# A change to a kernel

A Trainium2 kernel in Tile for eight cores. Each change is traced through the code before it is run; then its result is given, and at the end why.

## The inputs

From the reference program:

~~~python
kernel_name = 'mk_prb_d1_jaxref_r4_5e4d83'
~~~

The reference program's inputs, by name, type and shape, before any split over the cores:

~~~text
L0_attn_x: bfloat16 [2, 1024, 512]
L0_attn_Wq: bfloat16 [512, 512]
L0_attn_Wk: bfloat16 [512, 512]
L0_attn_Wv: bfloat16 [512, 512]
L0_attn_Wg: bfloat16 [512, 512]
L0_attn_Wo: bfloat16 [512, 512]
L0_attn_gamma: bfloat16 [512]
L0_attn_beta: bfloat16 [512]
L0_ffn_up_kernel: bfloat16 [512, 2048]
L0_ffn_up_bias: bfloat16 [2048]
L0_ffn_down_kernel: bfloat16 [2048, 512]
L0_ffn_down_bias: bfloat16 [512]
~~~

## The kernel

This version passes the check below. Parts that the changes do not touch are left out, as marked.

~~~python
import concourse.bass as bass
import concourse.tile as tile
from concourse import mybir
BF = mybir.dt.bfloat16
F32 = mybir.dt.float32
I16 = mybir.dt.int16
A = mybir.AluOpType
ACT = mybir.ActivationFunctionType
X = mybir.AxisListType.X
D = 512
EPS = 1e-5
_CORES8 = ("core_a", "core_b", "hbm")
def input_shard_spec():
    head = (("core_b", "hbm"), None)
    return {
        "L0_attn_Wq": head,
        "L0_attn_Wk": head,
        "L0_attn_Wv": head,
        "L0_attn_Wg": head,
        "L0_ffn_up_kernel": (None, _CORES8),
        "L0_ffn_down_kernel": (_CORES8, None),
    }
def kernel(tc: tile.TileContext, ins: dict, outs: list) -> None:
# ... lines 24 to 26 left out
    V, S, P, T = nc.vector, nc.scalar, nc.gpsimd, nc.tensor
# ... lines 28 to 31 left out
    ):
        def mk(shape, dt, name):
            return sb.tile(shape, dt, name=name)
        wup = mk([128, 8, 1024], BF, "wup")
        wdn = mk([128, 2, 8, 512], BF, "wdn")
        yr = mk([128, 8, 128], BF, "yr")
# ... lines 38 to 42 left out
        ) as cc:
# ... lines 44 to 49 left out
            for nm in ("g", "v", "k", "q"):
                wn[nm] = mk([128, 512], BF, "wn_" + nm)
            def load_w(eng, nm):
                eng.dma_start(out=wn[nm][:], in_=ins["L0_attn_W" + nm][:, :])
            xb = mk([128, 8, 512], BF, "xb")
            def load_x(n0, n1):
                nc.sync.dma_start(
                    out=xb[:, n0:n1, :],
                    in_=x[bass.ds(bidx, 1), 128 * n0:128 * n1, :].rearrange("o (n p) d -> p (o n) d", p=128),
                )
# ... lines 60 to 84 left out
            L = mk([128, 4, 32], BF, "Lmat")
# ... lines 86 to 101 left out
            H = mk([128, 8], BF, "Hmat")
# ... lines 103 to 105 left out
            P.affine_select(out=H[:], in_=H[:], compare_op=A.is_ge, fill=0.0, base=15,
                            pattern=[[16, 8]], channel_multiplier=-1)
            cm = mk([128, 4, 32], I16, "cmask")
            P.memset(cm[:], 1)
            cmask = mk([128, 8, 32], I16, "cmask8")
            for g in range(4):
                P.affine_select(out=cm[32 * g:32 * g + 32, 0, :], in_=cm[32 * g:32 * g + 32, 0, :],
                                compare_op=A.is_ge, fill=0, base=0, pattern=[[1, 32]], channel_multiplier=-1)
            V.tensor_copy(cmask[:], cm[:, 0:1, :].to_broadcast([128, 8, 32]))
            onesm = mk([128, 128], BF, "onesm")
            P.memset(onesm[:], 1.0)
            Asb = []
            for h in range(4):
                a = mk([128, 8, 32], BF, f"A{h}")
                P.memset(a[:], 0.0)
                Asb.append(a)
            nhalf = mk([128, 2], F32, "nhalf")
            P.memset(nhalf[:], -0.5)
            sel = mk([3, 128], BF, "sel")
# ... lines 125 to 129 left out
            dd1 = mk([128, 32, 16], F32, "dd1")
            M0 = mk([128, 32, 17], F32, "M0")
            M1 = mk([128, 32, 4, 4], F32, "M1")
            P.memset(dd0[:, :, 16:17], 0.0)
            P.memset(dd1[:, :, 15:16], 0.0)
            P.memset(M0[:, :, 16:17], 0.0)
            def quant(pq, wt, G, tag):
                am = mk([128, G, 4], F32, tag + "am")
                V.tensor_reduce(out=am[:], in_=pq, axis=X, op=A.max, apply_absolute_value=True)
                yield
                ab = mk([128, G, 4], BF, tag + "ab")
                V.tensor_scalar(out=ab[:], in0=am[:], scalar1=1e-30, scalar2=None, op0=A.max)
                yield
                sc4 = mk([128, G, 4], BF, tag + "sc4")
                V.tensor_scalar(out=sc4[:].bitcast(I16), in0=ab[:].bitcast(I16), scalar1=0x7F80, scalar2=None,
                                op0=A.bitwise_and)
                yield
                inv = mk([128, G, 4], BF, tag + "inv")
                V.tensor_scalar(out=inv[:].bitcast(I16), in0=sc4[:].bitcast(I16), scalar1=-1, scalar2=0x7F00 + 0x100,
                                op0=A.mult, op1=A.add)
                yield
                def over_rows(t):
                    return t[:].unsqueeze(2).to_broadcast([128, G, 32, 4])
                xs = mk([128, G, 32, 4], BF, tag + "xs")
                V.tensor_tensor(out=xs[:], in0=wt, in1=over_rows(inv), op=A.mult)
                yield
                pe = mk([128, G, 32, 4], BF, tag + "pe")
                V.tensor_scalar(out=pe[:].bitcast(I16), in0=xs[:].bitcast(I16), scalar1=0x7F80, scalar2=None,
                                op0=A.bitwise_and)
                yield
                V.tensor_scalar(out=xs[:].bitcast(I16), in0=xs[:].bitcast(I16), scalar1=1, scalar2=None,
                                op0=A.bitwise_or)
                yield
                V.tensor_scalar(out=pe[:], in0=pe[:], scalar1=1.0, scalar2=96.0, op0=A.max, op1=A.mult)
                yield
                V.tensor_tensor(out=xs[:], in0=xs[:], in1=pe[:], op=A.add)
                yield
                V.tensor_tensor(out=xs[:], in0=xs[:], in1=pe[:], op=A.subtract)
                yield
                V.tensor_scalar(out=xs[:], in0=xs[:], scalar1=6.0, scalar2=-6.0, op0=A.min, op1=A.max)
                yield
                sc = mk([128, G, 4], BF, tag + "sc")
                V.tensor_scalar(out=sc[:], in0=sc4[:], scalar1=0.25, scalar2=None, op0=A.mult)
                yield
                qf = mk([128, G, 128], BF, tag + "qf")
                V.tensor_tensor(out=qf[:].rearrange("p g (j b) -> p g j b", j=32), in0=xs[:],
                                in1=over_rows(sc), op=A.mult)
                yield qf
            def steps(g, n):
                for _ in range(n):
                    r = next(g)
                return r
            def evac(eng, out, in_):
                if eng is S:
                    S.copy(out=out, in_=in_)
                else:
                    eng.tensor_copy(out, in_)
# ... lines 187 to 204 left out
            psum = {}
            def w_mean(nm):
                junk = mk([128, 512], BF, "junk" + nm)
                sm = mk([128, 1], F32, "wsum" + nm)
                S.activation(out=junk[:], in_=wn[nm][:], func=ACT.Copy, accum_out=sm[:])
                mean[nm] = mk([128, 1], BF, "wnm" + nm)
                P.tensor_scalar(out=mean[nm][:], in0=sm[:], scalar1=-1.0 / D, scalar2=None, op0=A.mult)
            def w_transpose(nm):
                p_w = pw.tile([128, 4, 128], F32, name="p_w", tag="w")
                for kt in range(4):
                    T.matmul(p_w[:, kt, :], lhsT=wn[nm][:, 128 * kt:128 * kt + 128], rhs=ident[:], start=True, stop=False)
                    T.matmul(p_w[:, kt, :], lhsT=mean[nm][:].to_broadcast([128, 128]), rhs=ident[:], start=False, stop=True)
                psum["w" + nm] = p_w
            def w_evac(nm):
                S.activation(out=wT[:, :, wT_at[nm], :], in_=psum["w" + nm][:], func=ACT.Copy,
                             scale=-1.0 if nm == "g" else 1.0)
            def x_transpose(n):
                p_x = pt.tile([128, 4, 128], BF, name="p_x", tag="tr")
                for kt in range(4):
                    T.transpose(p_x[:, kt, :], xb[:, n, 128 * kt:128 * kt + 128], ident[:])
                psum["x", n] = p_x
            def x_evac(n, eng):
                evac(eng, xT[:, :, 128 * n:128 * n + 128], psum["x", n][:])
            def gram(n0):
                p_gm = pw.tile([128, 2, 129], F32, name="p_gm", tag="w")
                for i in range(2):
                    n = n0 + i
                    for kt in range(4):
                        xs = xT[:, kt, 128 * n:128 * n + 128]
                        T.matmul(p_gm[:, i, 0:128], lhsT=xs, rhs=xs, start=kt == 0, stop=kt == 3)
                    for kt in range(4):
                        xs = xT[:, kt, 128 * n:128 * n + 128]
                        T.matmul(p_gm[:, i, 128:129], lhsT=xs, rhs=onesm[:, 0:1], start=kt == 0, stop=kt == 3)
                psum["gm", n0] = p_gm
            def gram_read(n0):
                p_gm = psum["gm", n0]
                for i in range(2):
                    n = n0 + i
                    dj = mk([128, 128], F32, f"dj{n}")
                    V.scalar_tensor_tensor(out=dj[:], in0=p_gm[:, i, 0:128], scalar=1.0 / D, in1=ident[:],
                                           op0=A.mult, op1=A.mult, accum_out=ss[:, n:n + 1])
                V.tensor_copy(sx[:, n0:n0 + 2], p_gm[:, :, 128])
            def halves(hf):
                return slice(512 * hf, 512 * hf + 512), slice(4 * hf, 4 * hf + 4)
            def rstd(hf):
                _, n4 = halves(hf)
                V.scalar_tensor_tensor(out=m2[:, n4], in0=sx[:, n4], scalar=1.0 / (D * D), in1=sx[:, n4],
                                       op0=A.mult, op1=A.mult)
                V.scalar_tensor_tensor(out=ss[:, n4], in0=ss[:, n4], scalar=EPS, in1=m2[:, n4], op0=A.add,
                                       op1=A.subtract)
                lv = mk([128, 4], F32, f"lv{hf}")
                S.activation(out=lv[:], in_=ss[:, n4], func=ACT.Ln)
                S.activation(out=rs[:, n4], in_=lv[:], func=ACT.Exp, scale=-0.5)
                V.scalar_tensor_tensor(out=rs2[:, n4], in0=rs[:, n4], scalar=32.0 ** -0.5, in1=rs[:, n4],
                                       op0=A.mult, op1=A.mult)
            def vg(n):
                p_vg = pm.tile([128, 256], F32, name="p_vg", tag="mm")
                for kt in range(4):
                    T.matmul(p_vg[:], lhsT=xT[:, kt, 128 * n:128 * n + 128],
                             rhs=wT[:, kt, 2:4, :].rearrange("p a b -> p (a b)"), start=kt == 0, stop=kt == 3)
                psum["vg", n] = p_vg
            def vg_read(n, eng):
                p_vg = psum["vg", n]
                S.activation(out=ez[:, n, :], in_=p_vg[:, 128:256], func=ACT.Exp, scale=rs[:, n:n + 1])
                if eng is S:
                    S.activation(out=vt[:, n, :], in_=p_vg[:, 0:128], func=ACT.Copy, scale=rs2[:, n:n + 1])
                else:
                    eng.tensor_scalar(out=vt[:, n, :], in0=p_vg[:, 0:128], scalar1=rs2[:, n:n + 1], scalar2=None,
                                      op0=A.mult)
            def gate(hf):
                _, n4 = halves(hf)
                V.tensor_scalar(out=ez[:, n4, :], in0=ez[:, n4, :], scalar1=1e18, scalar2=None, op0=A.min)
                S.activation(out=gt[:, n4, :], in_=ez[:, n4, :], func=ACT.Ln, bias=1.0)
            def decay(hf):
                p_b = pm.tile([128, 512], F32, name="p_b", tag="mm")
                for i in range(4):
                    T.matmul(p_b[:, 128 * i:128 * i + 128], lhsT=gt[:, 4 * hf + i, :],
                             rhs=L[:].rearrange("p a b -> p (a b)"), start=True, stop=True)
                p_h = pm.tile([128, 4, 8], F32, name="p_h", tag="mm")
                for i in range(4):
                    T.matmul(p_h[:, i, :], lhsT=gt[:, 4 * hf + i, :], rhs=H[:], start=True, stop=True)
                psum["b", hf] = p_b
                psum["h", hf] = p_h
            def decay_read(hf):
                sl, _ = halves(hf)
                S.activation(out=en[:, sl], in_=psum["b", hf][:], func=ACT.Exp, scale=1.0)
                S.activation(out=ep[:, sl], in_=psum["b", hf][:], func=ACT.Exp, scale=-1.0)
                V.tensor_copy(hs[:, 32 * hf:32 * hf + 32], psum["h", hf][:].rearrange("p a b -> p (a b)"))
            def qk(nm, hf):
                sl, _ = halves(hf)
                p_qk = pw.tile([128, 512], F32, name="p_qk", tag="w")
                for kt in range(4):
                    T.matmul(p_qk[:], lhsT=wT[:, kt, wT_at[nm], :], rhs=xT[:, kt, sl], start=kt == 0, stop=kt == 3)
                psum[nm, hf] = p_qk
            def qk_read(nm, hf):
                sl, _ = halves(hf)
                dst, e = (k1, en) if nm == "k" else (q1, ep)
                V.scalar_tensor_tensor(out=dst[:, sl], in0=e[:, sl], scalar=1e30, in1=psum[nm, hf][:],
                                       op0=A.min, op1=A.mult)
            def k_transpose(hf):
                p_kt = pt.tile([128, 4, 128], BF, name="p_kt", tag="tr")
                for i in range(4):
                    n = 4 * hf + i
                    T.transpose(p_kt[:, i, :], k1[:, 128 * n:128 * n + 128], ident[:])
                psum["kt", hf] = p_kt
            def k_evac(hf):
                _, n4 = halves(hf)
                S.copy(out=kt_[:, n4, :], in_=psum["kt", hf][:])
# ... lines 313 to 315 left out
            xnT = mk([128, 4, 256], BF, "xnT")
            def own_stats():
                for t in range(2):
                    st = mk([128, 6], F32, f"sto{t}")
                    V.bn_stats(out=st[:], in_=xo[:, t, :])
                    V.bn_aggr(out=mvo[:, t, :], in_=st[:])
                veo = mk([128, 2], F32, "veo")
                V.tensor_scalar(out=veo[:], in0=mvo[:, :, 1], scalar1=EPS, scalar2=None, op0=A.add)
                P.tensor_tensor(out=rso[:], in0=veo[:], in1=nhalf[:], op=A.pow)
                P.tensor_tensor(out=r2[:], in0=rso[:], in1=rso[:], op=A.mult)
            xn = [mk([128, 4, 32, 4], BF, f"xn{t}") for t in range(2)]
            def own_norm(t):
                V.tensor_scalar(out=xn[t][:], in0=xo[:, t, :].rearrange("p (k b j) -> p k j b", j=32, b=4),
                                scalar1=mvo[:, t, 0:1], scalar2=rso[:, t:t + 1], op0=A.subtract, op1=A.mult)
            def own_transpose(t):
                p_x = pt.tile([128, 4, 128], BF, name="p_xn", tag="tr")
                for i in range(4):
                    T.transpose(p_x[:, i, :], xn[t][:, i].rearrange("p a b -> p (a b)"), ident[:])
                psum["xn", t] = p_x
            def own_evac(t, eng):
                evac(eng, xnT[:, :, 128 * t:128 * t + 128], psum["xn", t][:])
            ub = mk([128, 16], F32, "ub")
# ... lines 338 to 342 left out
            def vectors():
                V.tensor_copy(ubp[:], ubr[:].rearrange("p (h b j) -> p h j b", j=32, b=4))
                p_g = pt.tile([128, 24], BF, name="p_g", tag="tr")
                for fh in range(2):
                    T.transpose(p_g[:, 8 * fh:8 * fh + 8], ubp[:, fh].rearrange("p a b -> p (a b)"), ident[0:8, 0:8])
                T.transpose(p_g[:, 16:24], gbr[:], ident[0:8, 0:8])
                V.tensor_copy(ub[:], p_g[:, 0:16])
                V.tensor_copy(gf[:], p_g[:, 16:20])
                V.tensor_copy(gb[:].rearrange("p c t -> p t c"), p_g[:, 16:24].rearrange("p (t c) -> p t c", t=2))
            def wo_transpose(ot):
                p_w = pt.tile([128, 4, 128], BF, name="p_wo", tag="tr")
                for ct in range(4):
                    T.transpose(p_w[:, ct, :], wo_n[:, ot, 128 * ct:128 * ct + 128], ident[:])
                psum["wo", ot] = p_w
            def wo_evac(ot, eng):
                evac(eng, woT[:, :, 128 * ot:128 * ot + 128], psum["wo", ot][:])
            def wo_gamma():
                for ct in range(4):
                    V.tensor_scalar(out=wgT[:, ct, :], in0=woT[:, ct, :], scalar1=gf[:, ct:ct + 1], scalar2=None,
                                    op0=A.mult)
            def wo_rows():
                p_c = pm.tile([2, 512], F32, name="p_c", tag="mm")
                for ct in range(4):
                    T.matmul(p_c[:], lhsT=gb[:, ct, :], rhs=woT[:, ct, :], start=ct == 0, stop=ct == 3)
                V.tensor_copy(cb[0:2, :], p_c[:])
            hT = mk([128, 16, 256], BF, "hT")
            def up(ft):
                r, fh = ft // 2, ft % 2
                p_u = pm.tile([128, 256], F32, name="p_u", tag="mm")
                for i in range(4):
                    o = i * 256 + fh * 128
                    T.matmul(p_u[:], lhsT=wup[:, r, o:o + 128], rhs=xnT[:, i, :], start=i == 0, stop=i == 3)
                S.activation(out=hT[:, ft, :], in_=p_u[:], func=ACT.Gelu_apprx_tanh,
                             bias=ub[:, 8 * fh + r:8 * fh + r + 1])
            with tc.manual_schedule(engines={mybir.EngineType.PE, mybir.EngineType.DVE, mybir.EngineType.Activation}):
                with tc.psum_pool(name="pw", bufs=2) as pw, tc.psum_pool(name="pq", bufs=2) as pq:
                    wt_up = mk([128, 8, 32, 4], BF, "wt_up")
                    p_up = pq.tile([128, 8, 128], BF, name="p_up", tag="q")
                    up_src = p_up[:].rearrange("p g (b j) -> p g b j", j=32)
                    for nh in range(2):
                        for kt in range(4):
                            T.transpose(p_up[:, 4 * nh + kt, :], up_n[:, kt, 128 * nh:128 * nh + 128], ident[:])
                        g4 = slice(4 * nh, 4 * nh + 4)
                        S.copy(out=wt_up[:, g4].rearrange("p g j b -> p g b j"), in_=up_src[:, g4])
                    qu = quant(up_src, wt_up[:], 8, "u")
                    w_mean("g")
                    w_mean("v")
                    x_transpose(0)
                    x_transpose(1)
                    steps(qu, 4)
                    x_evac(0, V)
                    x_evac(1, S)
                    w_transpose("g")
                    w_transpose("v")
                    w_evac("g")
                    w_mean("k")
                    w_evac("v")
                    w_mean("q")
                    steps(qu, 2)
                    x_transpose(2)
                    x_transpose(3)
                    x_evac(2, V)
                    x_evac(3, S)
                    steps(qu, 2)
                    w_transpose("k")
                    w_evac("k")
                    gram(0)
                    x_transpose(4)
                    x_transpose(5)
                    w_transpose("q")
                    steps(qu, 2)
                    x_evac(4, V)
                    x_evac(5, S)
                    w_evac("q")
                    steps(qu, 2)
                    gram_read(0)
                    gram(2)
                    x_transpose(6)
                    x_transpose(7)
                    x_evac(6, V)
                    x_evac(7, S)
                    u_qf = steps(qu, 1)
                    gram_read(2)
                    rstd(0)
                    vg(0)
                    vg(1)
                    pb_up = pq.tile([128, 4, 256], BF, name="pb_up", tag="q")
                    for kt in range(4):
                        for nh in range(2):
                            T.transpose(pb_up[:, kt, 128 * nh:128 * nh + 128], u_qf[:, 4 * nh + kt, :], ident[:])
                    upq = mk([128, 4, 2, 32, 4], BF, "upq")
                    pbv = pb_up[:].rearrange("p i (h b j) -> p i h j b", j=32, h=2)
                    for i in range(4):
                        evac(V if i % 2 else S, upq[:, i], pbv[:, i])
                    inc_u = cc.remote_dma_broadcast_einops(
                        wup[:], upq[:].rearrange("p i h j b -> p (i h j b)"), remote_sem=cc.sems[0],
                        repeat="R p c -> S p R c")
                    cc.wait_inc(cc.sems[0], inc_u, acquire=[wup[:]])
                    gram(4)
                    gram(6)
                    wt_dn = mk([128, 8, 32, 4], BF, "wt_dn")
                    p_dn = pq.tile([128, 8, 128], BF, name="p_dn", tag="q")
                    dn_src = p_dn[:].rearrange("p g (b j) -> p g b j", j=32)
                    for dq in range(4):
                        for fh in range(2):
                            T.transpose(p_dn[:, 2 * dq + fh, :], dn_n[:, fh, 128 * dq:128 * dq + 128], ident[:])
                    qd = [quant(dn_src[:, 4 * ch:4 * ch + 4], wt_dn[:, 4 * ch:4 * ch + 4], 4, f"d{ch}") for ch in range(2)]
                    for n in range(2):
                        vg_read(n, V)
                    gram_read(4)
                    gram_read(6)
                    rstd(1)
                    qk("k", 0)
                    vg(2)
                    vg(3)
                    for n in range(2, 4):
                        vg_read(n, V)
                    qk("q", 0)
                    gate(0)
                    steps(qd[0], 4)
                    decay(0)
                    decay_read(0)
                    own_stats()
                    vg(4)
                    vg(5)
                    vg_read(4, S)
                    vg_read(5, S)
                    qk_read("k", 0)
                    for ch in range(2):
                        S.copy(out=wt_dn[:, 4 * ch:4 * ch + 4].rearrange("p g j b -> p g b j"),
                               in_=dn_src[:, 4 * ch:4 * ch + 4])
                    qk_read("q", 0)
                    vg(6)
                    vg(7)
                    k_transpose(0)
                    vg_read(6, V)
                    vg_read(7, V)
                    k_evac(0)
                    gate(1)
                    own_norm(0)
                    own_norm(1)
                    steps(qd[1], 4)
                    decay(1)
                    decay_read(1)
                    qk("k", 1)
                    qk("q", 1)
                    dd = mk([128, 32], F32, "dd")
                    hv = hs[:].rearrange("p (c t) -> p c t", t=2)
                    ds = mk([128, 31], F32, "dsum")
                    V.tensor_tensor(out=ds[:], in0=hv[:, 0:31, 1], in1=hv[:, 1:32, 0], op=A.add)
                    S.activation(out=dd[:, 0:31], in_=ds[:], func=ACT.Exp, scale=-1.0)
                    P.tensor_copy(dd0[:, :, 0:16], dd[:, 0:16].unsqueeze(1).to_broadcast([128, 32, 16]))
                    P.tensor_copy(dd1[:, :, 0:15], dd[:, 16:31].unsqueeze(1).to_broadcast([128, 32, 15]))
                    qk_read("k", 1)
                    qk_read("q", 1)
                    own_transpose(0)
                    own_transpose(1)
                    own_evac(0, S)
                    own_evac(1, V)
                    k_transpose(1)
                    k_evac(1)
                    vectors()
                with tc.psum_pool(name="pg", bufs=1) as pg:
                    GL = pg.tile([128, 4, 2, 8, 32], F32, name="GL")
                    for c in range(32):
                        n, s = c // 4, c % 4
                        for h in range(4):
                            hp = slice(32 * h, 32 * h + 32)
                            cs = slice(32 * c, 32 * c + 32)
                            T.matmul(GL[32 * s:32 * s + 32, h, 0, n, :], lhsT=k1[hp, cs], rhs=q1[hp, cs],
                                     start=True, stop=True)
                    for c in range(32):
                        n, s = c // 4, c % 4
                        sp = slice(32 * s, 32 * s + 32)
                        for h in range(4):
                            hp = slice(32 * h, 32 * h + 32)
                            T.matmul(GL[hp, s, 1, n, :], lhsT=kt_[sp, n, hp], rhs=vt[sp, n, hp], start=True, stop=True)
                    for q in range(4):
                        o0 = M0[:, :, 0:16].rearrange("p v (n s) -> p v n s", s=4)[:, :, :, q].rearrange("p v n -> p n v")
                        evac(V if q % 2 else S, o0, GL[:, q, 1, 0:4])
                    for q in range(4):
                        evac(V if q % 2 else S, M1[:, :, :, q].rearrange("p v n -> p n v"), GL[:, q, 1, 4:8])
                    for h in range(4):
                        V.copy_predicated(Asb[h][:], cmask[:], GL[:, h, 0])
                    up(0)
                    up(1)
                    T0 = mk([128, 32, 17], BF, "T0")
                    T1 = mk([128, 32, 16], BF, "T1")
                    V.tensor_tensor_scan(out=T0[:].rearrange("p a b -> p (a b)"),
                                         data0=M0[:].rearrange("p a b -> p (a b)"),
                                         data1=dd0[:].rearrange("p a b -> p (a b)"), initial=0.0, op0=A.add, op1=A.mult)
                    V.tensor_tensor(out=M1[:, :, 0, 0], in0=M1[:, :, 0, 0], in1=T0[:, :, 15], op=A.add)
                    V.tensor_tensor_scan(out=T1[:].rearrange("p a b -> p (a b)"),
                                         data0=M1[:].rearrange("p a b c -> p (a b c)"),
                                         data1=dd1[:].rearrange("p a b -> p (a b)"), initial=0.0, op0=A.add, op1=A.mult)
                    for c in range(32):
                        n, s = c // 4, c % 4
                        sp = slice(32 * s, 32 * s + 32)
                        for h in range(4):
                            hp = slice(32 * h, 32 * h + 32)
                            T.matmul(GL[hp, s, 0, n, :], lhsT=vt[sp, n, hp], rhs=Asb[h][sp, n, :], start=n == 0, stop=False)
                    p_k = pt.tile([1, 1], F32, name="p_k", tag="tr")
                    tc.keep_in_program_order(
                        T.matmul(p_k[:], lhsT=onesm[:, 0:1], rhs=onesm[:, 0:1], start=True, stop=True))
                    mark = mk([1, 1], F32, "mark")
                    marked = S.copy(out=mark[:], in_=p_k[:])
                    up(2)
                    up(3)
                    for c in range(1, 32):
                        n, s = c // 4, c % 4
                        cs = slice(32 * c, 32 * c + 32)
                        for h in range(4):
                            hp = slice(32 * h, 32 * h + 32)
                            m = T.matmul(GL[hp, s, 0, n, :],
                                         lhsT=T0[hp, :, c - 1] if c < 17 else T1[hp, :, c - 17],
                                         rhs=q1[hp, cs], start=False, stop=n == 7)
                            if c <= 4:
                                tc.add_manual_dep(m.ins, marked.ins.name, mybir.DependencyInfo(
                                    mybir.DependencyClass.Sync, mybir.DependencyReason.DATA),
                                    reason="row tiles of one bank in turn")
                    steps(qd[0], 8)
                    d_qf = [steps(qd[0], 1), None]
                    y = mk([128, 8, 4, 32], BF, "y")
                    for s in range(4):
                        evac(V if s % 2 else S, y[:, :, s, :], GL[:, s, 0])
                inc_y = cc.remote_dma_broadcast_einops(yr[:], y[:].rearrange("p n s t -> p (n s t)"),
                                                       remote_sem=cc.sems[3], rearrange="R p (S t) -> S p R t")
                cc.wait_inc(cc.sems[3], inc_y, acquire=[yr[:]])
                with tc.psum_pool(name="po", bufs=1) as po:
                    dnq = [mk([128, 512], BF, f"dnq{ch}") for ch in range(2)]
                    inc_d = [None, None]
                    def dn_send(ch):
                        pb = pt.tile([128, 2, 256], BF, name="pb_dn", tag="tr")
                        for fh in range(2):
                            for dq in range(2):
                                T.transpose(pb[:, fh, 128 * dq:128 * dq + 128], d_qf[ch][:, 2 * dq + fh, :], ident[:])
                        S.copy(out=dnq[ch][:], in_=pb[:].rearrange("p a b -> p (a b)"))
                        inc_d[ch] = cc.remote_dma_broadcast_einops(wdn[:, ch], dnq[ch][:], remote_sem=cc.sems[1 + ch],
                                                                   repeat="R p c -> S p R c")
                    dn_send(0)
# ... lines 583 to 596 left out
                    p_m = pt.tile([1, 256], F32, name="p_m", tag="tr")
                    p_s = pt.tile([128, 2, 2], F32, name="p_s", tag="tr")
# ... lines 599 to 620 left out
                    for t in range(2):
                        p_o = po.tile([128, 512], F32, name=f"p_o{t}")
# ... lines 623 to 628 left out
                    p_d = [po.tile([128, 512], F32, name=f"p_d{t}") for t in range(2)]
                    for ch in range(2):
                        cc.wait_inc(cc.sems[1 + ch], inc_d[ch], acquire=[wdn[:, ch]])
                        cs = slice(256 * ch, 256 * ch + 256)
                        for t in range(2):
# ... lines 634 to 641 left out
                            inc_o = cc.remote_dma_broadcast_einops(gath[:, :, t, cs], res[:, t, cs],
                                                                   remote_sem=cc.sems[4 + k], repeat="R p c -> S p R c")
                            cc.wait_inc(cc.sems[4 + k], inc_o, acquire=[gath[:, :, t, cs]])
                            nc.sync.dma_start(out=out[t, :, cs].rearrange("(r p) d -> p r d", p=128),
                                              in_=gath[:, :, t, cs])
~~~

## The check

Each version is built for the chip and then run in the instruction-level simulator with its race detector on. The run must end, and the outputs must be finite and agree with the reference within bounds. A version can fail by a data race, a semaphore race, a deadlock, NaN or inf, wrong values, a read of memory that it has not written, or a refusal by the build. The simulator fills memory that was never written with NaN and refuses most reads of bytes that still belong to an earlier tile. Tile gives a tile its slot at its first write; tiles of one tag take their slots in the order in which the code first writes them, while other ready work may be reordered; a deadlock over slots is found when the kernel is built.

## Change 1, to the kernel above

~~~diff
--- before.py
+++ after.py
@@ -114,11 +114,8 @@
             V.tensor_copy(cmask[:], cm[:, 0:1, :].to_broadcast([128, 8, 32]))
             onesm = mk([128, 128], BF, "onesm")
             P.memset(onesm[:], 1.0)
-            Asb = []
-            for h in range(4):
-                a = mk([128, 8, 32], BF, f"A{h}")
-                P.memset(a[:], 0.0)
-                Asb.append(a)
+            Asb = mk([128, 4, 8, 32], BF, "Asb")
+            P.memset(Asb[:], 0.0)
             nhalf = mk([128, 2], F32, "nhalf")
             P.memset(nhalf[:], -0.5)
             sel = mk([3, 128], BF, "sel")
@@ -135,8 +132,10 @@
             P.memset(M0[:, :, 16:17], 0.0)
             def quant(pq, wt, G, tag):
                 am = mk([128, G, 4], F32, tag + "am")
-                V.tensor_reduce(out=am[:], in_=pq, axis=X, op=A.max, apply_absolute_value=True)
-                yield
+                g = G // len(pq)
+                for k, part in enumerate(pq):
+                    V.tensor_reduce(out=am[:, g * k:g * k + g], in_=part, axis=X, op=A.max, apply_absolute_value=True)
+                    yield
                 ab = mk([128, G, 4], BF, tag + "ab")
                 V.tensor_scalar(out=ab[:], in0=am[:], scalar1=1e-30, scalar2=None, op0=A.max)
                 yield
@@ -228,22 +227,20 @@
             def gram(n0):
                 p_gm = pw.tile([128, 2, 129], F32, name="p_gm", tag="w")
                 for i in range(2):
-                    n = n0 + i
                     for kt in range(4):
-                        xs = xT[:, kt, 128 * n:128 * n + 128]
+                        xs = xT[:, kt, 128 * (n0 + i):128 * (n0 + i) + 128]
                         T.matmul(p_gm[:, i, 0:128], lhsT=xs, rhs=xs, start=kt == 0, stop=kt == 3)
                     for kt in range(4):
-                        xs = xT[:, kt, 128 * n:128 * n + 128]
+                        xs = xT[:, kt, 128 * (n0 + i):128 * (n0 + i) + 128]
                         T.matmul(p_gm[:, i, 128:129], lhsT=xs, rhs=onesm[:, 0:1], start=kt == 0, stop=kt == 3)
                 psum["gm", n0] = p_gm
             def gram_read(n0):
-                p_gm = psum["gm", n0]
                 for i in range(2):
                     n = n0 + i
                     dj = mk([128, 128], F32, f"dj{n}")
-                    V.scalar_tensor_tensor(out=dj[:], in0=p_gm[:, i, 0:128], scalar=1.0 / D, in1=ident[:],
+                    V.scalar_tensor_tensor(out=dj[:], in0=psum["gm", n0][:, i, 0:128], scalar=1.0 / D, in1=ident[:],
                                            op0=A.mult, op1=A.mult, accum_out=ss[:, n:n + 1])
-                V.tensor_copy(sx[:, n0:n0 + 2], p_gm[:, :, 128])
+                V.tensor_copy(sx[:, n0:n0 + 2], psum["gm", n0][:, :, 128])
             def halves(hf):
                 return slice(512 * hf, 512 * hf + 512), slice(4 * hf, 4 * hf + 4)
             def rstd(hf):
@@ -257,23 +254,28 @@
                 S.activation(out=rs[:, n4], in_=lv[:], func=ACT.Exp, scale=-0.5)
                 V.scalar_tensor_tensor(out=rs2[:, n4], in0=rs[:, n4], scalar=32.0 ** -0.5, in1=rs[:, n4],
                                        op0=A.mult, op1=A.mult)
-            def vg(n):
-                p_vg = pm.tile([128, 256], F32, name="p_vg", tag="mm")
-                for kt in range(4):
-                    T.matmul(p_vg[:], lhsT=xT[:, kt, 128 * n:128 * n + 128],
-                             rhs=wT[:, kt, 2:4, :].rearrange("p a b -> p (a b)"), start=kt == 0, stop=kt == 3)
-                psum["vg", n] = p_vg
-            def vg_read(n, eng):
-                p_vg = psum["vg", n]
-                S.activation(out=ez[:, n, :], in_=p_vg[:, 128:256], func=ACT.Exp, scale=rs[:, n:n + 1])
-                if eng is S:
-                    S.activation(out=vt[:, n, :], in_=p_vg[:, 0:128], func=ACT.Copy, scale=rs2[:, n:n + 1])
-                else:
-                    eng.tensor_scalar(out=vt[:, n, :], in0=p_vg[:, 0:128], scalar1=rs2[:, n:n + 1], scalar2=None,
-                                      op0=A.mult)
+            def vg(n0):
+                p_vg = pm.tile([128, 2, 256], F32, name="p_vg", tag="mm")
+                for i in range(2):
+                    n = n0 + i
+                    for kt in range(4):
+                        T.matmul(p_vg[:, i, :], lhsT=xT[:, kt, 128 * n:128 * n + 128],
+                                 rhs=wT[:, kt, 2:4, :].rearrange("p a b -> p (a b)"), start=kt == 0, stop=kt == 3)
+                psum["vg", n0] = p_vg
+            def vg_read(n0):
+                p_vg = psum["vg", n0]
+                for i in range(2):
+                    n = n0 + i
+                    S.activation(out=ez[:, n, :], in_=p_vg[:, i, 128:256], func=ACT.Exp, scale=rs[:, n:n + 1])
+                for i in range(2):
+                    n = n0 + i
+                    V.tensor_scalar(out=vt[:, n, :], in0=p_vg[:, i, 0:128], scalar1=rs2[:, n:n + 1], scalar2=None,
+                                    op0=A.mult)
+            def gate_clamp(hf):
+                _, n4 = halves(hf)
+                V.tensor_scalar(out=ez[:, n4, :], in0=ez[:, n4, :], scalar1=1e18, scalar2=None, op0=A.min)
             def gate(hf):
                 _, n4 = halves(hf)
-                V.tensor_scalar(out=ez[:, n4, :], in0=ez[:, n4, :], scalar1=1e18, scalar2=None, op0=A.min)
                 S.activation(out=gt[:, n4, :], in_=ez[:, n4, :], func=ACT.Ln, bias=1.0)
             def decay(hf):
                 p_b = pm.tile([128, 512], F32, name="p_b", tag="mm")
@@ -292,7 +294,7 @@
                 V.tensor_copy(hs[:, 32 * hf:32 * hf + 32], psum["h", hf][:].rearrange("p a b -> p (a b)"))
             def qk(nm, hf):
                 sl, _ = halves(hf)
-                p_qk = pw.tile([128, 512], F32, name="p_qk", tag="w")
+                p_qk = (pq if hf else pw).tile([128, 512], F32, name="p_qk", tag="q" if hf else "w")
                 for kt in range(4):
                     T.matmul(p_qk[:], lhsT=wT[:, kt, wT_at[nm], :], rhs=xT[:, kt, sl], start=kt == 0, stop=kt == 3)
                 psum[nm, hf] = p_qk
@@ -374,118 +376,121 @@
                     T.matmul(p_u[:], lhsT=wup[:, r, o:o + 128], rhs=xnT[:, i, :], start=i == 0, stop=i == 3)
                 S.activation(out=hT[:, ft, :], in_=p_u[:], func=ACT.Gelu_apprx_tanh,
                              bias=ub[:, 8 * fh + r:8 * fh + r + 1])
+            warm = mk([128, 512], BF, "warm")
             with tc.manual_schedule(engines={mybir.EngineType.PE, mybir.EngineType.DVE, mybir.EngineType.Activation}):
                 with tc.psum_pool(name="pw", bufs=2) as pw, tc.psum_pool(name="pq", bufs=2) as pq:
+                    p_dummy = pm.tile([128, 512], F32, name="p_dummy", tag="mm")
+                    def spin(n):
+                        for _ in range(n):
+                            T.matmul(p_dummy[:], lhsT=warm[:, 0:128], rhs=warm[:], start=True, stop=True)
+                    V.memset(warm[:], 0.0)
+                    spin(6)
                     wt_up = mk([128, 8, 32, 4], BF, "wt_up")
-                    p_up = pq.tile([128, 8, 128], BF, name="p_up", tag="q")
-                    up_src = p_up[:].rearrange("p g (b j) -> p g b j", j=32)
+                    up_src = []
                     for nh in range(2):
+                        p_up = pq.tile([128, 4, 128], BF, name="p_up", tag="q")
                         for kt in range(4):
-                            T.transpose(p_up[:, 4 * nh + kt, :], up_n[:, kt, 128 * nh:128 * nh + 128], ident[:])
-                        g4 = slice(4 * nh, 4 * nh + 4)
-                        S.copy(out=wt_up[:, g4].rearrange("p g j b -> p g b j"), in_=up_src[:, g4])
+                            T.transpose(p_up[:, kt, :], up_n[:, kt, 128 * nh:128 * nh + 128], ident[:])
+                        up_src.append(p_up[:].rearrange("p g (b j) -> p g b j", j=32))
+                    w_mean("g")
+                    for nh in (1, 0):
+                        S.copy(out=wt_up[:, 4 * nh:4 * nh + 4].rearrange("p g j b -> p g b j"), in_=up_src[nh])
                     qu = quant(up_src, wt_up[:], 8, "u")
-                    w_mean("g")
+                    spin(2)
                     w_mean("v")
                     x_transpose(0)
                     x_transpose(1)
-                    steps(qu, 4)
+                    steps(qu, 5)
+                    w_transpose("g")
+                    x_evac(1, S)
+                    steps(qu, 2)
                     x_evac(0, V)
-                    x_evac(1, S)
-                    w_transpose("g")
                     w_transpose("v")
                     w_evac("g")
                     w_mean("k")
                     w_evac("v")
-                    w_mean("q")
                     steps(qu, 2)
                     x_transpose(2)
                     x_transpose(3)
+                    x_evac(3, S)
+                    w_mean("q")
                     x_evac(2, V)
-                    x_evac(3, S)
+                    gram(0)
+                    w_transpose("k")
                     steps(qu, 2)
-                    w_transpose("k")
-                    w_evac("k")
-                    gram(0)
                     x_transpose(4)
                     x_transpose(5)
+                    x_evac(5, S)
+                    w_evac("k")
+                    x_evac(4, V)
+                    gram(2)
                     w_transpose("q")
-                    steps(qu, 2)
-                    x_evac(4, V)
-                    x_evac(5, S)
+                    x_transpose(6)
+                    x_transpose(7)
+                    x_evac(7, S)
                     w_evac("q")
                     steps(qu, 2)
+                    u_qf = steps(qu, 1)
+                    x_evac(6, V)
                     gram_read(0)
-                    gram(2)
-                    x_transpose(6)
-                    x_transpose(7)
-                    x_evac(6, V)
-                    x_evac(7, S)
-                    u_qf = steps(qu, 1)
                     gram_read(2)
                     rstd(0)
+                    gram(4)
+                    gram(6)
                     vg(0)
-                    vg(1)
-                    pb_up = pq.tile([128, 4, 256], BF, name="pb_up", tag="q")
-                    for kt in range(4):
-                        for nh in range(2):
-                            T.transpose(pb_up[:, kt, 128 * nh:128 * nh + 128], u_qf[:, 4 * nh + kt, :], ident[:])
+                    vg(2)
+                    pb_up = []
+                    for i in range(2):
+                        pb = pq.tile([128, 2, 256], BF, name="pb_up", tag="q")
+                        for k in range(2):
+                            for nh in range(2):
+                                T.transpose(pb[:, k, 128 * nh:128 * nh + 128], u_qf[:, 4 * nh + 2 * i + k, :], ident[:])
+                        pb_up.append(pb)
                     upq = mk([128, 4, 2, 32, 4], BF, "upq")
-                    pbv = pb_up[:].rearrange("p i (h b j) -> p i h j b", j=32, h=2)
-                    for i in range(4):
-                        evac(V if i % 2 else S, upq[:, i], pbv[:, i])
+                    for i, eng in ((0, S), (1, V)):
+                        for k in range(2):
+                            evac(eng, upq[:, 2 * i + k].rearrange("p h j b -> p h b j"),
+                                 pb_up[i][:, k].rearrange("p (h b j) -> p h b j", j=32, h=2))
                     inc_u = cc.remote_dma_broadcast_einops(
                         wup[:], upq[:].rearrange("p i h j b -> p (i h j b)"), remote_sem=cc.sems[0],
                         repeat="R p c -> S p R c")
                     cc.wait_inc(cc.sems[0], inc_u, acquire=[wup[:]])
-                    gram(4)
-                    gram(6)
+                    gram_read(4)
+                    gram_read(6)
+                    rstd(1)
                     wt_dn = mk([128, 8, 32, 4], BF, "wt_dn")
                     p_dn = pq.tile([128, 8, 128], BF, name="p_dn", tag="q")
                     dn_src = p_dn[:].rearrange("p g (b j) -> p g b j", j=32)
                     for dq in range(4):
                         for fh in range(2):
                             T.transpose(p_dn[:, 2 * dq + fh, :], dn_n[:, fh, 128 * dq:128 * dq + 128], ident[:])
-                    qd = [quant(dn_src[:, 4 * ch:4 * ch + 4], wt_dn[:, 4 * ch:4 * ch + 4], 4, f"d{ch}") for ch in range(2)]
-                    for n in range(2):
-                        vg_read(n, V)
-                    gram_read(4)
-                    gram_read(6)
-                    rstd(1)
+                    qd = [quant([dn_src[:, 4 * ch:4 * ch + 4]], wt_dn[:, 4 * ch:4 * ch + 4], 4, f"d{ch}")
+                          for ch in range(2)]
                     qk("k", 0)
-                    vg(2)
-                    vg(3)
-                    for n in range(2, 4):
-                        vg_read(n, V)
                     qk("q", 0)
+                    vg_read(0)
+                    vg_read(2)
+                    own_stats()
+                    gate_clamp(0)
+                    vg(4)
+                    vg(6)
+                    vg_read(4)
                     gate(0)
+                    vg_read(6)
+                    gate_clamp(1)
+                    gate(1)
+                    decay(0)
                     steps(qd[0], 4)
-                    decay(0)
                     decay_read(0)
-                    own_stats()
-                    vg(4)
-                    vg(5)
-                    vg_read(4, S)
-                    vg_read(5, S)
-                    qk_read("k", 0)
                     for ch in range(2):
                         S.copy(out=wt_dn[:, 4 * ch:4 * ch + 4].rearrange("p g j b -> p g b j"),
                                in_=dn_src[:, 4 * ch:4 * ch + 4])
+                    qk_read("k", 0)
                     qk_read("q", 0)
-                    vg(6)
-                    vg(7)
+                    qk("k", 1)
                     k_transpose(0)
-                    vg_read(6, V)
-                    vg_read(7, V)
-                    k_evac(0)
-                    gate(1)
-                    own_norm(0)
-                    own_norm(1)
-                    steps(qd[1], 4)
                     decay(1)
                     decay_read(1)
-                    qk("k", 1)
-                    qk("q", 1)
                     dd = mk([128, 32], F32, "dd")
                     hv = hs[:].rearrange("p (c t) -> p c t", t=2)
                     ds = mk([128, 31], F32, "dsum")
@@ -493,14 +498,19 @@
                     S.activation(out=dd[:, 0:31], in_=ds[:], func=ACT.Exp, scale=-1.0)
                     P.tensor_copy(dd0[:, :, 0:16], dd[:, 0:16].unsqueeze(1).to_broadcast([128, 32, 16]))
                     P.tensor_copy(dd1[:, :, 0:15], dd[:, 16:31].unsqueeze(1).to_broadcast([128, 32, 15]))
+                    steps(qd[1], 4)
+                    qk("q", 1)
+                    k_evac(0)
                     qk_read("k", 1)
                     qk_read("q", 1)
+                    k_transpose(1)
+                    k_evac(1)
+                    own_norm(0)
+                    own_norm(1)
                     own_transpose(0)
                     own_transpose(1)
                     own_evac(0, S)
                     own_evac(1, V)
-                    k_transpose(1)
-                    k_evac(1)
                     vectors()
                 with tc.psum_pool(name="pg", bufs=1) as pg:
                     GL = pg.tile([128, 4, 2, 8, 32], F32, name="GL")
@@ -517,13 +527,8 @@
                         for h in range(4):
                             hp = slice(32 * h, 32 * h + 32)
                             T.matmul(GL[hp, s, 1, n, :], lhsT=kt_[sp, n, hp], rhs=vt[sp, n, hp], start=True, stop=True)
-                    for q in range(4):
-                        o0 = M0[:, :, 0:16].rearrange("p v (n s) -> p v n s", s=4)[:, :, :, q].rearrange("p v n -> p n v")
-                        evac(V if q % 2 else S, o0, GL[:, q, 1, 0:4])
-                    for q in range(4):
-                        evac(V if q % 2 else S, M1[:, :, :, q].rearrange("p v n -> p n v"), GL[:, q, 1, 4:8])
-                    for h in range(4):
-                        V.copy_predicated(Asb[h][:], cmask[:], GL[:, h, 0])
+                    S.copy(out=M0[:, :, 0:16].rearrange("p v (n s) -> p s n v", s=4), in_=GL[:, :, 1, 0:4])
+                    S.copy(out=M1[:].rearrange("p v n s -> p s n v"), in_=GL[:, :, 1, 4:8])
                     up(0)
                     up(1)
                     T0 = mk([128, 32, 17], BF, "T0")
@@ -531,6 +536,7 @@
                     V.tensor_tensor_scan(out=T0[:].rearrange("p a b -> p (a b)"),
                                          data0=M0[:].rearrange("p a b -> p (a b)"),
                                          data1=dd0[:].rearrange("p a b -> p (a b)"), initial=0.0, op0=A.add, op1=A.mult)
+                    V.copy_predicated(Asb[:], cmask[:].unsqueeze(1).to_broadcast([128, 4, 8, 32]), GL[:, :, 0])
                     V.tensor_tensor(out=M1[:, :, 0, 0], in0=M1[:, :, 0, 0], in1=T0[:, :, 15], op=A.add)
                     V.tensor_tensor_scan(out=T1[:].rearrange("p a b -> p (a b)"),
                                          data0=M1[:].rearrange("p a b c -> p (a b c)"),
@@ -540,7 +546,7 @@
                         sp = slice(32 * s, 32 * s + 32)
                         for h in range(4):
                             hp = slice(32 * h, 32 * h + 32)
-                            T.matmul(GL[hp, s, 0, n, :], lhsT=vt[sp, n, hp], rhs=Asb[h][sp, n, :], start=n == 0, stop=False)
+                            T.matmul(GL[hp, s, 0, n, :], lhsT=vt[sp, n, hp], rhs=Asb[sp, h, n, :], start=n == 0, stop=False)
                     p_k = pt.tile([1, 1], F32, name="p_k", tag="tr")
                     tc.keep_in_program_order(
                         T.matmul(p_k[:], lhsT=onesm[:, 0:1], rhs=onesm[:, 0:1], start=True, stop=True))
@@ -562,11 +568,14 @@
                                     reason="row tiles of one bank in turn")
                     steps(qd[0], 8)
                     d_qf = [steps(qd[0], 1), None]
-                    y = mk([128, 8, 4, 32], BF, "y")
-                    for s in range(4):
-                        evac(V if s % 2 else S, y[:, :, s, :], GL[:, s, 0])
-                inc_y = cc.remote_dma_broadcast_einops(yr[:], y[:].rearrange("p n s t -> p (n s t)"),
-                                                       remote_sem=cc.sems[3], rearrange="R p (S t) -> S p R t")
+                    y = [mk([128, 8, 2, 32], BF, f"y{i}") for i in range(2)]
+                    for i, eng in ((0, S), (1, V)):
+                        evac(eng, y[i][:].rearrange("p n s t -> p s n t"), GL[:, 2 * i:2 * i + 2, 0])
+                inc_y = 0
+                for i in range(2):
+                    inc_y += cc.remote_dma_broadcast_einops(
+                        yr[:, :, 64 * i:64 * i + 64], y[i][:].rearrange("p n s t -> p (n s t)"),
+                        remote_sem=cc.sems[3], rearrange="R p (S t) -> S p R t")
                 cc.wait_inc(cc.sems[3], inc_y, acquire=[yr[:]])
                 with tc.psum_pool(name="po", bufs=1) as po:
                     dnq = [mk([128, 512], BF, f"dnq{ch}") for ch in range(2)]
~~~

### Trace

1. Hunks in diff order:
- `Asb` becomes one [128,4,8,32] BF tile with a single memset.
- `quant` takes a list `pq` and reduces once per part.
- `gram` and `gram_read` are respelled; the tile stays in `pw`, tag "w".
- `vg` and `vg_read` work on pairs, [128,2,256] F32, tag "mm". The clamp is split out as `gate_clamp`.
- `qk` for half 1 moves to `pq`, tag "q".
- New `warm`, `p_dummy` (tag "mm") and `spin`.
- `p_up` and `pb_up` become two tiles each, tag "q". The first block is reordered throughout.
- The M0 and M1 evacuations become two ScalarE copies. `copy_predicated` becomes one instruction and moves after the first scan.
- `y` becomes two tiles, sent by two broadcasts on `cc.sems[3]`.

2. Is the generator count still right? `quant` had 13 yields: am, ab, sc4, inv, xs, pe, or, max/mult, add, subtract, clip, sc, qf. With two parts the upper one has 14. The calls are 5+2+2+2+2+1 = 14, so `u_qf` receives `qf`. Each `qd` has a one-element list, hence 13; `qd[0]` takes 4+8+1. For "u", g = 8//2 = 4, so `am[:, 0:4]` and `am[:, 4:8]` are both written before `ab`. The first `wt_up` read comes on yield 6, after both `S.copy` instructions into `wt_up`.

3. Warm-up: `V.memset(warm[:], 0.0)` comes before `spin(6)`. `p_dummy` is 512 fp32, one bank, and each matmul has `start=True`. `spin(2)` is the last access, so its slot is free before `vg(0)`.

4. Tag "q", two slots. `p_up` 0 and 1 fill both; their readers are the `S.copy` pair and the two reduces, all issued before `pb_up`. The `pb_up` tiles are evacuated before `p_dn` is written. `qk("k", 1)` takes the slot beside `p_dn`. `qk("q", 1)` needs the slot of `p_dn`, whose last readers are the `dn_src` copies and the reduce of `qd[1]`; `steps(qd[1], 4)` stands directly before it. No cycle arises here.

5. Tag "mm": the `bufs` of `pm` is on a left-out line. With two slots: `vg(0)` and `vg(2)` are read before `vg(4)` and `vg(6)`. Those are read before `decay(0)`, and `decay_read(0)` precedes `decay(1)`. Each pair closes.

6. Tag "w", `bufs=2` in the printed line `tc.psum_pool(name="pw", bufs=2)`. Call the slots A and B; a [128,4,128] F32 tile is 2 KiB, one bank.
- `w_transpose("g")` takes A, `w_transpose("v")` takes B.
- `w_evac("g")` and `w_evac("v")` release both.
- `gram(0)` takes A. Its only readers are in `gram_read(0)`.
- `w_transpose("k")` takes B; `w_evac("k")` releases it.
- `gram(2)` takes B. Its readers are in `gram_read(2)`.
- `w_transpose("q")` is the next first write of this tag. A is held by `gram(0)`, B by `gram(2)`, and neither has been read yet.

7. Can `gram_read(0)` run while that write waits? On VectorE the lines in front of it are `steps(qu, 2)`, `u_qf = steps(qu, 1)` and `x_evac(6, V)`, then `gram_read(0)`. `x_evac(6, V)` copies from the PSUM tile of `x_transpose(6)`. On TensorE the printed order is `gram(2)`, `w_transpose("q")`, `x_transpose(6)`, `x_transpose(7)`. So `x_transpose(6)` stands behind `w_transpose("q")`.

8. The edges form a ring:
- `w_transpose("q")` needs a slot released by `gram_read(0)` or `gram_read(2)`.
- `gram_read(0)` stands behind `x_evac(6, V)` on VectorE.
- `x_evac(6, V)` needs `x_transpose(6)`.
- `x_transpose(6)` stands behind `w_transpose("q")` on TensorE.

9. Could the scheduler lift `x_transpose(6)` ahead? Its tag is "tr", so the order within tag "w" does not forbid that. But the block is under `tc.manual_schedule(engines={mybir.EngineType.PE, mybir.EngineType.DVE, mybir.EngineType.Activation})`, which names both engines of the ring, so their written order is read as their issue order. The hardware gives no relief: the Trainium skill's TensorE page lets that queue pull only weight loads ahead, while matmuls stay in program order, and a transpose is a matmul. One doubt remains: `tc.keep_in_program_order` appears inside the same block, which could mean that the schedule leaves some freedom elsewhere.

10. Does the older order have the same ring? There `w_transpose("k")` and `w_evac("k")` precede `gram(0)`. So k takes A, `gram(0)` takes B, and q takes A after k's evacuation. `gram_read(0)` then precedes `gram(2)`, and no PE line between needs an unread slot. The ring comes from moving `gram(2)` ahead of `w_transpose("q")` while both reads stay behind `x_evac(6, V)`. Taking the slots in rotation is no better: `gram(2)` would itself wait for A.

11. Remaining places. `M0[:, :, 0:16].rearrange("p v (n s) -> p s n v", s=4)` matches `GL[:, :, 1, 0:4]` as [s, n, v], and M1 likewise with n from 4 to 8. The merged predicated copy reads `GL[:, :, 0]` as [4,8,32] against a mask broadcast over h. It precedes the matmuls that overwrite region 0 and read `Asb[sp, h, n, :]`, so Tile's tracked dependencies order them.

12. The clamp `gate_clamp(0)` follows `vg_read(0)` and `vg_read(2)`, which write `ez` 0 to 3; `gate_clamp(1)` follows `vg_read(6)`. `rstd(1)` precedes `vg_read(4)`, so `rs` 4 to 7 is written.

13. The two sends fill `yr[:, :, 0:64]` and `yr[:, :, 64:128]` from n-major [8,2,32] tiles. One wait takes the sum `inc_y`, so it passes only with both complete.

14. Weighing: the arithmetic, shapes and counts hold. The ring over the two "w" slots does not depend on timing and would be met while the schedule is built, before any value is computed. One escape would be a scheduler that moves `x_transpose(6)` past a blocked write despite the manual order. The forecast is a deadlock over slots, with TensorE stuck at `w_transpose("q")`.

Verdict before the run: it deadlocks (chance of passing: 17 in 100).

### Result

The version deadlocked.

~~~text
concourse.bass_interp.DeadlockException: Deadlock detected!
Tile p_w_384 (needed by I-385, InstMatmult from kernel.py::214) is waiting for a slot of tag 'w' of pool 'pw' (bufs=2); all of that tag's slots are held by p_gm_326, p_gm_367.
If the tiles on a line above must be live at the same time, raise bufs= for their tag or give some of them another tag.
Core 0, ins I-386, InstMatmult from kernel.py::215 deadlocked waiting for instruction I-385, InstMatmult from kernel.py::214 to start in instruction I-386
Core 0, ins I-387, InstMatmult from kernel.py::214 deadlocked waiting for instruction I-386, InstMatmult from kernel.py::215 to start in instruction I-387
Core 0, ins I-388, InstMatmult from kernel.py::215 deadlocked waiting for instruction I-386, InstMatmult from kernel.py::215 to start in instruction I-388
Core 0, ins I-388, InstMatmult from kernel.py::215 deadlocked waiting for instruction I-387, InstMatmult from kernel.py::214 to start in instruction I-388
Core 0, ins I-389, InstMatmult from kernel.py::214 deadlocked waiting for instruction I-386, InstMatmult from kernel.py::215 to start in instruction I-389
Core 0, ins I-390, InstMatmult from kernel.py::215 deadlocked waiting for instruction I-386, InstMatmult from kernel.py::215 to start in instruction I-390
Core 0, ins I-391, InstMatmult from kernel.py::214 deadlocked waiting for instruction I-390, InstMatmult from kernels/tile_own_5
~~~

## Trying a fix

Steps 6 to 8 found this ring. `p_w_384` is the tile of `w_transpose("q")`; its two holders `p_gm_326` and `p_gm_367` are those of `gram(0)` and `gram(2)`. A repair has to let `gram_read(0)` free a slot without waiting for `x_transpose(6)`.

~~~diff
--- before.py
+++ after.py
@@ -432,6 +432,6 @@
                     steps(qu, 2)
                     u_qf = steps(qu, 1)
+                    gram_read(0)
                     x_evac(6, V)
-                    gram_read(0)
                     gram_read(2)
                     rstd(0)
~~~

Ahead of `x_evac(6, V)`, `gram_read(0)` needs only `gram(0)`, which TensorE issues before the blocked write. The q tile then takes that slot, `gram(4)` the one freed by `gram_read(2)`, and `gram(6)` the one freed by `w_evac("q")`. The count of generator steps is unchanged. The later tags "q", "tr" and "mm" close if the left-out pools have two slots each, which is likely. A second fault in the reworked evacuations or sends remains the main risk. Chance of passing: 83 in 100.

The patched version passed the check.

The run confirms that the ring is gone and that no second fault stood behind it for the check; it was not run on a chip. The patch cures the fault and gives up the copy of `x_evac(6, V)` ahead of `gram_read(0)`. "has to let `gram_read(0)` free a slot" is too strong: `x_transpose(6)` ahead of `w_transpose("q")` opens the ring too. "needs only `gram(0)`" omits `ident` and the VectorE lines ahead. Which of `gram(4)` and `gram(6)` takes which freed slot is not settled by the printed code; each has one either way. Tag "q" has a printed `bufs=2`; two slots for the others was a guess.

## Why change 1 failed

The rule, from the code and the message: a tile's slot frees only after its last access, which for `gram(0)` and `gram(2)` is a read. Under a manual schedule, a later first write that needs this slot must not stand ahead, on one engine whose order it fixes, of work that this access depends on.

The old kernel wrote the q tile before that of `gram(2)`, when only `gram(0)` held a slot of tag "w" and `w_evac("k")` freed the other. It also kept `gram_read(0)` ahead of `gram(2)` and of `x_evac(6, V)`. Change 1 put `gram(2)` ahead of `w_transpose("q")` and `gram_read(0)` behind `x_evac(6, V)`, and the ring needs both moves.

On a chip. The build stops while the instructions are being ordered, so no program exists and nothing reaches a chip.

The trace in hindsight. The forecast of the trace was right. Steps 6 to 8 decided it and hold, and the patched version's pass bears them out.

Step 10 is false in one word: it says that both reads "stay" behind `x_evac(6, V)`, but in the older order `gram_read(0)` stood ahead of `gram(2)` and of `x_evac(6, V)`. Only `gram_read(2)` stayed behind. The patched version puts `gram_read(0)` ahead of `x_evac(6, V)` again and leaves it after `gram(2)`. Step 13 is loosely worded: `cc.wait_inc` itself executes nothing, and it is the later reads of `yr` that wait for the sum; its conclusion holds.

Step 9 left a doubt whether `tc.manual_schedule` gives some freedom; the result settles that none was used to lift `x_transpose(6)`. Its point about the chip's queue was not needed, since the build stopped. Step 5 assumed two slots for "mm", as `bufs` of `pm` is left out.

To carry over. When instructions are reordered under a manual schedule, list for each pool tag the first writes in order and the last access of each tile that holds a slot. Then check that no such access is, or waits for, work issued behind the write that needs its slot.
